# LayerNorm, patch attention and a two-layer windowed-attention transformer, added to input

A Trainium2 kernel in raw Bass, and a series of changes to it. Each change is traced through the code, then its result is given.

The input is normalized token by token, transposed into `xin`, and passed through a patch attention over the first 520 tokens that fills the front of `x_patch` in seven trips. Two transformer layers follow: each walks 16 tiles of 128 tokens with `over_tiles`, doing shifted-token projection, normalized and rotated queries and keys, windowed softmax attention and a residual into `x1`, then a LayerNorm and a gated feed-forward over four spans of 512 columns. The tensor engine does matmuls and transposes into eight PSUM banks, the scalar engine exponentials, logarithms, Gelu and copies, the vector engine reductions and elementwise work, and gpsimd the staging, shifting and probability scaling. Tiles alternate between two parity buffers such as `k_t`, `q_diag` and `v_tok`. Each engine runs its own program, and named semaphores with counts computed from the tile number n order them.

## The inputs

The reference program's inputs, by name, type and shape:

~~~text
L0_attn_x: float32 [1, 2048, 128]
L0_attn_Wqkv: float32 [384, 128]
L0_attn_Wout: float32 [128, 128]
L0_attn_bout: float32 [128]
L0_ffn_wqkv: float32 [2, 128, 1536]
L0_ffn_q_scale: float32 [2, 64]
L0_ffn_k_scale: float32 [2, 64]
L0_ffn_wo: float32 [2, 512, 128]
L0_ffn_ln_g: float32 [2, 128]
L0_ffn_ln_b: float32 [2, 128]
L0_ffn_w1: float32 [2, 128, 682]
L0_ffn_b1: float32 [2, 682]
L0_ffn_w2: float32 [2, 341, 128]
L0_ffn_b2: float32 [2, 128]
~~~

## The kernel

This version passes the check below.

~~~python
from contextlib import ExitStack
import numpy as np
import concourse.bass as bass
import concourse.mybir as mybir
from concourse.alu_op_type import AluOpType as ALU
F32 = mybir.dt.float32
BF16 = mybir.dt.bfloat16
ACT = mybir.ActivationFunctionType
AX = mybir.AxisListType
P = 128
N = 2048
DIM = 128
TILES = N // P
LAYERS = 2
HEADS, DH = 8, 64
HALF = DH // 2
INNER = HEADS * DH
WINDOW = 64
CHUNKS = INNER // P
QK_SCALE = 8.0
HID = int(DIM * 4 * 2 / 3)
HID_PARTS = [(0, 128), (128, 128), (256, HID - 256)]
LN_EPS = 1e-5
WIDE = 512
SPANS = N // WIDE
MASKED = -1e30
PATCH, SHIFT = 20, 2
BLOCK = PATCH * SHIFT
PATCH_BLOCKS = 13
PATCHED = PATCH_BLOCKS * BLOCK
A_HEADS, A_DH = 16, 8
A_SCALE = A_DH ** -0.5
A_STEP = 2 * BLOCK
A_STEPS = -(-PATCHED // A_STEP)
A_WIN = 112
QUADS = 4
LN_SHIFT = 2.0 ** 16
LN_UNSHIFT = float(np.log(2.0 ** 8))
NORM_FLOOR_SQ = 1e-24
def constants():
    half_idx = np.arange(0, DH, 2, dtype=np.float32)
    inv_freq = (1.0 / 10000.0 ** (half_idx / DH)).astype(np.float32)
    t = np.arange(N, dtype=np.float32)
    freqs = (t[:, None] * inv_freq[None, :]).astype(np.float32).astype(np.float64)
    base = (half_idx.astype(np.float64) + 0.4 * DH) / (1.4 * DH)
    scale = base[None, :] ** ((t.astype(np.float64)[:, None] - N // 2) / (WINDOW // 2))
    cos, sin = np.cos(freqs), np.sin(freqs)
    def table(parts):
        full = np.stack([np.concatenate(x, 1) for x in parts], 1).astype(np.float32)
        return np.ascontiguousarray(full.reshape(TILES, P, 2, DH).transpose(1, 0, 2, 3))
    qs, ks = scale * QK_SCALE, 1.0 / scale
    cos_t = table([(cos * qs, cos * qs), (cos * ks, cos * ks)])
    sin_t = table([(sin * qs, -sin * qs), (sin * ks, -sin * ks)])
    ident = np.eye(P, dtype=np.float32)
    i = np.arange(P)[:, None] % WINDOW
    j = np.arange(2 * WINDOW)[None, :]
    usual = np.where((j >= i) & (j <= i + WINDOW), 0.0, MASKED)
    first = np.where((j >= WINDOW) & (j <= i + WINDOW), 0.0, MASKED)
    mask = np.stack([np.tile(usual, (1, 4)), np.concatenate([first, usual] * 2, 1)], 1)
    center = ident - 1.0 / P
    mean = np.full((P, P), 1.0 / P, np.float32)
    head_of = (np.arange(P)[:, None] % 32) // A_DH == np.arange(4)[None, :]
    key_head = np.arange(4 * PATCH) // PATCH
    value_head = (np.arange(P) % 32) // A_DH
    value_mask = np.zeros((P, P), np.float32)
    value_mask[:4 * PATCH] = key_head[:, None] == value_head[None, :]
    small = np.concatenate([ident, center, mean, value_mask, head_of], 1).astype(np.float32)
    import ml_dtypes
    masks = np.concatenate([ident, mask.reshape(P, -1)], 1).astype(ml_dtypes.bfloat16)
    return {"cos_t": cos_t, "sin_t": sin_t, "small": small, "masks": masks}
def pack_vectors(ffn_b1, ffn_ln_g, ffn_ln_b, ffn_b2, attn_bout):
    b1 = np.zeros((LAYERS, 2, 3 * P), np.float32)
    b1[:, :, :HID] = np.reshape(ffn_b1, (LAYERS, 2, HID))
    rows = [b1.reshape(12, P), ffn_ln_g, ffn_ln_b, ffn_b2, np.reshape(attn_bout, (1, P))]
    return np.concatenate([np.asarray(r) for r in rows], 0).T
def after(eng, sem, count):
    if not isinstance(count, int) or count > 0:
        eng.wait_ge(sem, count)
def over_tiles(eng, layer, start, step):
    n0 = layer * TILES
    start(n0, 0, 0)
    step(n0, 0, 0, True, False)
    step(n0 + 1, 1, 1, False, False)
    with eng.Fori(1, TILES // 2 - 1) as i:
        step(i * 2 + n0, i * 2, 0, False, False)
        step(i * 2 + (n0 + 1), i * 2 + 1, 1, False, False)
    step(n0 + TILES - 2, TILES - 2, 0, False, False)
    step(n0 + TILES - 1, TILES - 1, 1, False, True)
def cols(start, size):
    return slice(start, start + size) if isinstance(start, int) else bass.ds(start, size)
def build(nc, x, a_wqkv_t, a_wout_t, wqkv, q_scale, k_scale, wo, w1, w2, vectors_d,
          cos_d, sin_d, small_d, masks_d, out):
    ctx = ExitStack()
    with ctx:
        def sb(name, shape, dt=F32):
            return ctx.enter_context(nc.sbuf_tensor(name, shape, dt))
        def sem(name):
            return ctx.enter_context(nc.semaphore(name))
        small = sb("small", [P, 4 * P + 4])
        ident, center_w, mean_w = small[:, 0:P], small[:, P:2 * P], small[:, 2 * P:3 * P]
        value_mask, head_mask = small[:, 3 * P:4 * P], small[:, 4 * P:4 * P + 4]
        masks = sb("masks", [P, P + 2 * WIDE], BF16)
        ident_bf, usual_mask, first_mask = masks[:, 0:P], masks[:, P:P + WIDE], masks[:, P + WIDE:]
        cos_raw = sb("cos_raw", [P, TILES, 2, DH])
        sin_raw = sb("sin_raw", [P, TILES, 2, DH])
        cos_w = sb("cos_w", [P, TILES, 2, DH])
        sin_w = sb("sin_w", [P, TILES, 2, DH])
        qk_scale = sb("qk_scale", [P, LAYERS, 2, DH])
        a_wqkv_s = sb("a_wqkv_s", [P, 3 * DIM])
        a_wout_s = sb("a_wout_s", [P, DIM])
        wqkv_s = sb("wqkv_s", [P, LAYERS, 3 * INNER])
        wo_s = sb("wo_s", [P, LAYERS, CHUNKS, DIM])
        w1_s = sb("w1_s", [P, LAYERS, 2 * HID])
        w2_s = sb("w2_s", [P, LAYERS, 3, DIM])
        vectors = sb("vectors", [P, 19])
        b1_s = vectors[:, 0:12].rearrange("p (l a c) -> p l a c", l=LAYERS, a=2)
        vec_s = vectors[:, 12:19]
        b2_out = sb("b2_out", [P, 1])
        eps_s = sb("eps_s", [P, 2])
        x_raw = sb("x_raw", [P, TILES, DIM])
        xn_tok = sb("xn_tok", [P, TILES, DIM])
        stats = sb("stats", [P, TILES, 6])
        mv = sb("mv", [P, TILES, 2])
        ln0 = sb("ln0", [P, TILES])
        rstd0 = sb("rstd0", [P, TILES])
        xin = sb("xin", [P, 1 + N])
        x1 = sb("x1", [P, N])
        x1_shift = sb("x1_shift", [P, 1 + N])
        x_patch = sb("x_patch", [P, N])
        hn = xn_tok[:].rearrange("p t d -> p (t d)")
        stage = [sb(f"stage{i}", [P, P]) for i in range(2)]
        sq = sb("sq", [P, 2 * INNER])
        ss = sb("ss", [P, 2 * HEADS])
        ssc = sb("ssc", [P, 2 * HEADS])
        lnss = sb("lnss", [P, 2 * HEADS])
        rnorm = sb("rnorm", [P, 2 * HEADS])
        qkn = sb("qkn", [P, 2 * INNER])
        rot1 = sb("rot1", [P, 2 * INNER])
        rot2 = sb("rot2", [P, 2 * INNER])
        q_diag = [sb(f"q_diag{i}", [P, CHUNKS, 2, P]) for i in range(2)]
        k_t = [sb(f"k_t{i}", [P, CHUNKS, WINDOW + P]) for i in range(2)]
        v_tok = [sb(f"v_tok{i}", [P, INNER]) for i in range(2)]
        v_off = [sb(f"v_off{i}", [P, INNER]) for i in range(2)]
        neg_max = sb("neg_max", [P, 8])
        row_sum = sb("row_sum", [P, 8])
        row_inv = sb("row_inv", [P, 8])
        probs = sb("probs", [P, 8, P])
        probs_n = sb("probs_n", [P, 8, P])
        probs_t = sb("probs_t", [P, 8, P])
        o_t = sb("o_t", [P, INNER])
        ln_sq = [sb(f"ln_sq{i}", [P, WIDE]) for i in range(2)]
        ln_log = [sb(f"ln_log{i}", [P, WIDE]) for i in range(2)]
        ln_rstd = [sb(f"ln_rstd{i}", [P, WIDE]) for i in range(2)]
        gelu_s = [sb(f"gelu{i}", [P, WIDE]) for i in range(2)]
        hh = sb("hh", [P, 3, WIDE])
        sum_t = sb("sum_t", [P, WIDE])
        out_s = sb("out_s", [P, WIDE])
        a_x = sb("a_x", [P, A_WIN])
        a_rep = sb("a_rep", [P, 4, 4, PATCH])
        a_q = sb("a_q", [P, A_WIN])
        a_k = sb("a_k", [P, 4, A_WIN])
        a_v = sb("a_v", [4 * PATCH, 4, DIM])
        a_max = sb("a_max", [P, A_HEADS])
        a_dif = sb("a_dif", [P, A_HEADS, PATCH])
        a_p = sb("a_p", [P, A_HEADS, PATCH])
        a_sum = sb("a_sum", [P, A_HEADS])
        a_inv = sb("a_inv", [P, A_HEADS])
        a_pn = sb("a_pn", [P, A_HEADS, PATCH])
        a_pt = sb("a_pt", [4 * PATCH, WIDE])
        a_o = sb("a_o", [P, DIM])
        ps = ctx.enter_context(nc.psum_tensor("ps", [P, 8 * WIDE], F32))
        def bank(b, n=1):
            return ps[:, b * WIDE:(b + n) * WIDE]
        qk_ps = bank(0, 2)
        v_ps = bank(2)
        s_ps = [bank(3), bank(4)]
        ot_ps = bank(5)
        y_ps = bank(6)
        cen_ps = [bank(0), bank(1)]
        var_ps = [bank(2), bank(3)]
        gate_ps = [bank(0), bank(1)]
        lin_ps = [bank(2), bank(3)]
        ffn_ps = bank(4)
        tr_ps = bank(5)
        a_s = bank(0, 4).rearrange("p (g c) -> p g c", g=4)[:, :, 0:4 * PATCH]
        a_q_ps = bank(4)[:, 0:A_WIN]
        a_k_ps = bank(5)[:, 0:A_WIN]
        a_vr = bank(6)
        a_tp = bank(4)
        a_op = bank(7)
        t0_ps = [bank(0), bank(1)]
        x_in = sem("x_in")
        const_in = sem("const_in")
        aw_in = sem("aw_in")
        tab_in = sem("tab_in")
        w_in = sem("w_in")
        fw_in = sem("fw_in")
        zeroed = sem("zeroed")
        stat_done = sem("stat_done")
        mv_done = sem("mv_done")
        ln0_done = sem("ln0_done")
        rstd0_done = sem("rstd0_done")
        xn_done = sem("xn_done")
        xn_tr = sem("xn_tr")
        xin0_done = sem("xin0_done")
        a_staged = sem("a_staged")
        a_qk_done = sem("a_qk_done")
        a_vr_done = sem("a_vr_done")
        a_q_done = sem("a_q_done")
        a_k_done = sem("a_k_done")
        a_v_done = sem("a_v_done")
        a_s_done = sem("a_s_done")
        a_max_done = sem("a_max_done")
        a_dif_done = sem("a_dif_done")
        a_p_done = sem("a_p_done")
        a_sum_done = sem("a_sum_done")
        a_inv_done = sem("a_inv_done")
        a_pn_done = sem("a_pn_done")
        a_tp_done = sem("a_tp_done")
        a_pt_done = sem("a_pt_done")
        a_op_done = sem("a_op_done")
        a_o_done = sem("a_o_done")
        a_ot_done = sem("a_ot_done")
        a_out_done = sem("a_out_done")
        patch_done = sem("patch_done")
        tables_done = sem("tables_done")
        staged = sem("staged")
        qk_ready = sem("qk_ready")
        v_ready = sem("v_ready")
        sq_done = sem("sq_done")
        ss_done = sem("ss_done")
        lnss_done = sem("lnss_done")
        rnorm_done = sem("rnorm_done")
        qkn_done = sem("qkn_done")
        rot_done = sem("rot_done")
        qkt_ready = sem("qkt_ready")
        qkt_evac = sem("qkt_evac")
        v_evac = sem("v_evac")
        v_off_in = sem("v_off_in")
        s_ready = sem("s_ready")
        max_done = sem("max_done")
        probs_done = sem("probs_done")
        inv_done = sem("inv_done")
        probs_n_done = sem("probs_n_done")
        pt_ready = sem("pt_ready")
        pt_evac = sem("pt_evac")
        ot_ready = sem("ot_ready")
        ot_evac = sem("ot_evac")
        y_ready = sem("y_ready")
        x1_done = sem("x1_done")
        x1_shifted = sem("x1_shifted")
        cen_ready = sem("cen_ready")
        ln_sq_done = sem("ln_sq_done")
        var_ready = sem("var_ready")
        ln_log_done = sem("ln_log_done")
        ln_rstd_done = sem("ln_rstd_done")
        hn_scaled = sem("hn_scaled")
        hn_done = sem("hn_done")
        gate_ready = sem("gate_ready")
        lin_ready = sem("lin_ready")
        gelu_done = sem("gelu_done")
        hh_done = sem("hh_done")
        ffn_ready = sem("ffn_ready")
        x2_done = sem("x2_done")
        tr_ready = sem("tr_ready")
        out_done = sem("out_done")
        stored = sem("stored")
        block = ctx.enter_context(nc.Block())
        @block.sync
        def _(sp):
            sp.dma_start(x_raw[:], x.rearrange("a (t p) d -> p (a t) d", p=P)).then_inc(x_in, 16)
            sp.dma_start(small[:], small_d).then_inc(const_in, 16)
            sp.dma_start(masks[:], masks_d).then_inc(const_in, 16)
            sp.dma_start(a_wqkv_s[:], a_wqkv_t).then_inc(aw_in, 16)
            sp.dma_start(cos_raw[:], cos_d).then_inc(tab_in, 16)
            sp.dma_start(sin_raw[:], sin_d).then_inc(tab_in, 16)
            for part, scale in enumerate((q_scale, k_scale)):
                sp.dma_start(qk_scale[:, :, part, :], scale.partition_broadcast(P)).then_inc(tab_in, 16)
            sp.dma_start(wqkv_s[:], wqkv.rearrange("l p n -> p l n")).then_inc(w_in, 16)
            sp.dma_start(wo_s[:], wo.rearrange("l (c p) n -> p l c n", p=P)).then_inc(w_in, 16)
            sp.dma_start(w1_s[:], w1.rearrange("l p n -> p l n")).then_inc(fw_in, 16)
            sp.dma_start(a_wout_s[:], a_wout_t).then_inc(fw_in, 16)
            for c, (at, size) in enumerate(HID_PARTS):
                sp.dma_start(w2_s[0:size, :, c, :],
                             w2[:, at:at + size, :].rearrange("l p n -> p l n")).then_inc(fw_in, 16)
            sp.dma_start(vectors[:], vectors_d).then_inc(fw_in, 16)
            def shift_values(n, parity):
                after(sp, v_evac, n + 1)
                sp.dma_start(v_off[parity][0:WINDOW, :], v_tok[1 - parity][WINDOW:P, :]).then_inc(v_off_in, 16)
                sp.dma_start(v_off[parity][WINDOW:P, :], v_tok[parity][0:WINDOW, :]).then_inc(v_off_in, 16)
            def start(n, t, parity):
                shift_values(n, parity)
            def step(n, t, parity, first, last):
                if not last:
                    shift_values(n + 1, 1 - parity)
            sp.wait_ge(zeroed, 5)
            for layer in range(LAYERS):
                over_tiles(sp, layer, start, step)
            for j in range(SPANS):
                sp.wait_ge(out_done, j + 1)
                sp.dma_start(out[0, cols(j * WIDE, WIDE), :].rearrange("(q p) d -> p q d", p=P),
                             out_s[:].rearrange("p (q d) -> p q d", q=4)).then_inc(stored, 16)
            sp.wait_ge(stored, 16 * SPANS)
        @block.gpsimd
        def _(pool):
            pool.memset(xin[:, 0:1], 0.0).then_inc(zeroed, 1)
            pool.memset(x1_shift[:, 0:1], 0.0).then_inc(zeroed, 1)
            pool.memset(v_tok[1][:], 0.0).then_inc(zeroed, 1)
            pool.memset(k_t[0][:], 0.0).then_inc(zeroed, 1)
            pool.memset(eps_s[:, 0:1], LN_EPS).then_inc(zeroed, 1)
            pool.memset(eps_s[:, 1:2], LN_UNSHIFT).then_inc(zeroed, 1)
            for parity in range(2):
                pool.memset(q_diag[parity][:], 0.0).then_inc(zeroed, 1)
            def make_stage(layer, n, t, parity, own_done):
                after(pool, probs_n_done, own_done)
                after(pool, v_ready, n - 1)
                pool.tensor_copy(stage[parity][0:64, :], xin[0:64, cols(t * P + 1, P)]).then_inc(staged, 1)
                pool.tensor_copy(stage[parity][64:P, :], xin[64:P, cols(t * P, P)]).then_inc(staged, 1)
            def normalize(n, g, own_done):
                after(pool, staged, own_done)
                after(pool, x1_shifted, 2 * n)
                after(pool, inv_done, 2 * n + (g + 1))
                after(pool, pt_ready, 2 * n + (g - 1))
                pool.tensor_tensor(probs_n[:, 4 * g:4 * g + 4, :], probs[:, 4 * g:4 * g + 4, :],
                                   row_inv[:, 4 * g:4 * g + 4].unsqueeze(2).broadcast_to([P, 4, P]),
                                   ALU.mult).then_inc(probs_n_done, 1)
            def shift_x1(n, t):
                after(pool, x1_done, n + 1)
                pool.tensor_copy(x1_shift[0:64, cols(t * P, P)], x1[0:64, cols(t * P, P)]).then_inc(x1_shifted, 1)
                pool.tensor_copy(x1_shift[64:P, cols(t * P + 1, P)], x1[64:P, cols(t * P, P)]).then_inc(x1_shifted, 1)
            for layer in range(LAYERS):
                if layer == 0:
                    pool.wait_ge(xin0_done, SPANS)
                else:
                    pool.wait_ge(x2_done, SPANS)
                def start(n, t, parity):
                    make_stage(layer, n, t, parity, 2 * n)
                    make_stage(layer, n + 1, t + 1, 1 - parity, 2 * n)
                def step(n, t, parity, first, last):
                    for g in range(2):
                        normalize(n, g, 2 * n + (2 if last else 4))
                    if not (isinstance(t, int) and t + 2 >= TILES):
                        make_stage(layer, n + 2, t + 2, parity, 2 * n + 2)
                    else:
                        pool.wait_ge(probs_n_done, 2 * n + 2)
                    shift_x1(n, t)
                over_tiles(pool, layer, start, step)
        @block.tensor
        def _(pe):
            pe.wait_ge(const_in, 32)
            for g in range(SPANS):
                pe.wait_ge(xn_done, 4 * g + 4)
                if g >= 2:
                    pe.wait_ge(xin0_done, g - 1)
                for q in range(4):
                    mm = pe.transpose(t0_ps[g % 2][:, q * P:(q + 1) * P], xn_tok[:, 4 * g + q, :], ident)
                mm.then_inc(xn_tr, 1)
            pe.wait_ge(aw_in, 16)
            pe.wait_ge(xin0_done, SPANS)
            with pe.Fori(0, A_STEPS) as it:
                after(pe, a_staged, 3 * it + 3)
                pe.matmul(a_q_ps, a_wqkv_s[:, 0:DIM], a_x[:], start=True, stop=True)
                pe.matmul(a_k_ps, a_wqkv_s[:, DIM:2 * DIM], a_x[:],
                          start=True, stop=True).then_inc(a_qk_done, 1)
                after(pe, a_q_done, it + 1)
                after(pe, a_k_done, it + 1)
                for j in range(4):
                    mm = pe.matmul(a_vr[0:4 * PATCH, j * DIM:(j + 1) * DIM],
                                   a_rep[:, j, :, :].rearrange("p r i -> p (r i)"),
                                   a_wqkv_s[:, 2 * DIM:3 * DIM], start=True, stop=True)
                mm.then_inc(a_vr_done, 1)
                for j in range(4):
                    at = BLOCK * (j // 2) + j % 2
                    for g in range(QUADS):
                        mm = pe.matmul(a_s[32 * j:32 * j + 32, g, :],
                                       a_q[32 * g:32 * g + 32, at:at + 63:SHIFT],
                                       a_k[32 * g:32 * g + 32, :, at:at + BLOCK - 1:SHIFT],
                                       start=True, stop=True)
                mm.then_inc(a_s_done, 1)
                after(pe, a_pn_done, it + 1)
                for g in range(QUADS):
                    mm = pe.transpose(a_tp[0:4 * PATCH, g * P:(g + 1) * P],
                                      a_pn[:, 4 * g:4 * g + 4, :].rearrange("p h k -> p (h k)"), ident)
                mm.then_inc(a_tp_done, 1)
                after(pe, a_pt_done, it + 1)
                after(pe, a_v_done, it + 1)
                for j in range(4):
                    for g in range(QUADS):
                        mm = pe.matmul(a_op[32 * j:32 * j + 32, 32 * g:32 * g + 32],
                                       a_pt[:, g * P + 32 * j:g * P + 32 * j + 32],
                                       a_v[:, j, 32 * g:32 * g + 32], start=True, stop=True)
                mm.then_inc(a_op_done, 1)
                after(pe, a_o_done, it + 1)
                pe.transpose(a_op[:, P:2 * P], a_o[:], ident).then_inc(a_ot_done, 1)
            pe.wait_ge(a_out_done, A_STEPS)
            pe.wait_ge(w_in, 32)
            for layer in range(LAYERS):
                def project(n, parity):
                    after(pe, staged, 2 * n + 2)
                    after(pe, qkt_evac, 4 * n)
                    pe.matmul(qk_ps[:, 0:INNER], stage[parity][:], wqkv_s[:, layer, 0:INNER],
                              start=True, stop=True)
                    pe.matmul(qk_ps[:, INNER:], stage[parity][:], wqkv_s[:, layer, INNER:2 * INNER],
                              start=True, stop=True).then_inc(qk_ready, 1)
                    after(pe, v_evac, n)
                    pe.matmul(v_ps, stage[parity][:], wqkv_s[:, layer, 2 * INNER:],
                              start=True, stop=True).then_inc(v_ready, 1)
                def turn(n):
                    after(pe, rot_done, 3 * n + 3)
                    for part in range(2):
                        for c in range(CHUNKS):
                            at = part * INNER + c * P
                            pe.matmul(qk_ps[:, at:at + P], rot1[:, at:at + P], ident,
                                      start=True, stop=False, is_transpose=True)
                            mm = pe.matmul(qk_ps[:, at:at + P], rot2[:, at:at + P], ident,
                                           start=False, stop=True, is_transpose=True)
                        mm.then_inc(qkt_ready, 1)
                def scores(n, parity, g, first):
                    after(pe, qkt_evac, 4 * n + 4)
                    after(pe, pt_evac, 2 * n + (g - 1))
                    pe.matmul(s_ps[g], ident_bf, first_mask if first else usual_mask,
                              start=True, stop=False, skip_group_check=True)
                    for cw in range(4):
                        c, w = 2 * g + cw // 2, cw % 2
                        mm = pe.matmul(s_ps[g][:, cw * P:(cw + 1) * P], q_diag[parity][:, c, w, :],
                                       k_t[parity][:, c, w * WINDOW:w * WINDOW + P],
                                       start=False, stop=True, skip_group_check=True)
                    mm.then_inc(s_ready, 1)
                def turn_probs(n, g):
                    after(pe, probs_n_done, 2 * n + (g + 1))
                    for cw in range(4):
                        mm = pe.transpose(s_ps[g][:, cw * P:(cw + 1) * P], probs_n[:, 4 * g + cw, :], ident)
                    mm.then_inc(pt_ready, 1)
                def weigh_values(n, parity, g):
                    after(pe, pt_evac, 2 * n + (g + 1))
                    if g == 0:
                        after(pe, v_off_in, 32 * n + 32)
                        after(pe, ot_evac, n)
                    for cw in range(4):
                        c, w = 2 * g + cw // 2, cw % 2
                        v = (v_off if w == 0 else v_tok)[parity]
                        for h in range(2):
                            head = (2 * c + h) * DH
                            mm = pe.matmul(ot_ps[64 * h:64 * h + 64, c * P + w * WINDOW:c * P + (w + 1) * WINDOW],
                                           v[:, head:head + DH],
                                           probs_t[:, 4 * g + cw, h * WINDOW:(h + 1) * WINDOW],
                                           start=True, stop=True)
                    if g == 1:
                        mm.then_inc(ot_ready, 1)
                def project_out(n):
                    after(pe, ot_evac, n + 1)
                    after(pe, x1_done, n)
                    for c in range(CHUNKS):
                        mm = pe.matmul(y_ps[:, 0:P], wo_s[:, layer, c, :], o_t[:, c * P:(c + 1) * P],
                                       start=(c == 0), stop=(c == CHUNKS - 1))
                    mm.then_inc(y_ready, 1)
                def start(n, t, parity):
                    project(n, parity)
                    turn(n)
                def step(n, t, parity, first, last):
                    scores(n, parity, 0, first)
                    scores(n, parity, 1, first)
                    if not last:
                        project(n + 1, 1 - parity)
                    turn_probs(n, 0)
                    turn_probs(n, 1)
                    weigh_values(n, parity, 0)
                    if not last:
                        turn(n + 1)
                    weigh_values(n, parity, 1)
                    project_out(n)
                over_tiles(pe, layer, start, step)
                pe.wait_ge(x1_shifted, 2 * TILES * (layer + 1))
                def centered(j):
                    jj = SPANS * layer + j
                    after(pe, hn_scaled, jj - 1)
                    pe.matmul(cen_ps[j % 2], center_w, x1_shift[:, j * WIDE:(j + 1) * WIDE],
                              start=True, stop=True).then_inc(cen_ready, 1)
                centered(0)
                for j in range(SPANS):
                    jj = SPANS * layer + j
                    if j + 1 < SPANS:
                        centered(j + 1)
                    after(pe, ln_sq_done, jj + 1)
                    after(pe, ln_log_done, jj - 1)
                    pe.matmul(var_ps[j % 2], mean_w, ln_sq[j % 2][:], start=True, stop=True).then_inc(var_ready, 1)
                if layer == 0:
                    pe.wait_ge(fw_in, 16 * 6)
                pe.wait_ge(hn_done, SPANS * (layer + 1))
                if layer == LAYERS - 1:
                    pe.wait_ge(patch_done, 1)
                with pe.Fori(0, SPANS) as j:
                    jj = j + SPANS * layer
                    for c, (at, size) in enumerate(HID_PARTS):
                        after(pe, hh_done, 3 * jj if c < 2 else 3 * jj + 1)
                        pe.matmul(gate_ps[c % 2][0:size, :], w1_s[:, layer, HID + at:HID + at + size],
                                  hn[:, cols(j * WIDE, WIDE)], start=True, stop=True).then_inc(gate_ready, 1)
                        pe.matmul(lin_ps[c % 2][0:size, :], w1_s[:, layer, at:at + size],
                                  hn[:, cols(j * WIDE, WIDE)], start=True, stop=True).then_inc(lin_ready, 1)
                    after(pe, x2_done, jj)
                    if layer == LAYERS - 1:
                        pe.matmul(ffn_ps, a_wout_s[:], x_patch[:, cols(j * WIDE, WIDE)], start=True, stop=False)
                    for c, (at, size) in enumerate(HID_PARTS):
                        after(pe, hh_done, 3 * jj + (c + 1))
                        mm = pe.matmul(ffn_ps, w2_s[0:size, layer, c, :], hh[0:size, c, :],
                                       start=(c == 0 and layer < LAYERS - 1), stop=(c == 2))
                    mm.then_inc(ffn_ready, 1)
                    if layer == LAYERS - 1:
                        after(pe, x2_done, jj + 1)
                        after(pe, out_done, j)
                        for q in range(4):
                            mm = pe.transpose(tr_ps[:, q * P:(q + 1) * P], sum_t[:, q * P:(q + 1) * P], ident)
                        mm.then_inc(tr_ready, 1)
        @block.scalar
        def _(act):
            act.preload_act_table_set("natural_log_exp_and_others")
            act.wait_ge(zeroed, 8)
            act.wait_ge(mv_done, TILES)
            act.activation(ln0[:], mv[:, :, 1], ACT.Ln, bias=eps_s[:, 0:1]).then_inc(ln0_done, 1)
            act.wait_ge(ln0_done, 1)
            act.activation(rstd0[:], ln0[:], ACT.Exp, scale=-0.5).then_inc(rstd0_done, 1)
            for g in range(SPANS):
                act.wait_ge(xn_tr, g + 1)
                act.copy(xin[:, 1 + g * WIDE:1 + (g + 1) * WIDE], t0_ps[g % 2]).then_inc(xin0_done, 1)
            with act.Fori(0, A_STEPS) as it:
                after(act, a_qk_done, it + 1)
                act.mul(a_q[:], a_q_ps, A_SCALE).then_inc(a_q_done, 1)
                after(act, a_dif_done, it + 1)
                act.activation(a_p[:], a_dif[:], ACT.Exp).then_inc(a_p_done, 1)
                after(act, a_tp_done, it + 1)
                act.copy(a_pt[:], a_tp[0:4 * PATCH, :]).then_inc(a_pt_done, 1)
            for layer in range(LAYERS):
                def norms(n):
                    after(act, qk_ready, n + 1)
                    act.activation(sq[:], qk_ps, ACT.Square).then_inc(sq_done, 1)
                def inverse_norms(n):
                    after(act, ss_done, 2 * n + 2)
                    act.activation(lnss[:], ssc[:], ACT.Ln, scale=LN_SHIFT).then_inc(lnss_done, 1)
                    after(act, lnss_done, n + 1)
                    act.activation(rnorm[:], lnss[:], ACT.Exp, scale=-0.5, bias=eps_s[:, 1:2]).then_inc(rnorm_done, 1)
                def take_v(n, parity):
                    after(act, v_ready, n + 1)
                    after(act, v_off_in, 32 * n)
                    act.copy(v_tok[parity][:], v_ps).then_inc(v_evac, 1)
                def take_qk(n, parity, layers_last=False):
                    after(act, qkt_ready, 2 * n + 1)
                    for h in range(2):
                        rows = slice(64 * h, 64 * h + 64)
                        act.copy(q_diag[parity][rows, :, :, 64 * h:64 * h + 64].rearrange("p c w q -> p (c w) q"),
                                 qk_ps[rows, 0:INNER].rearrange("p (cw q) -> p cw q", q=WINDOW)
                                 ).then_inc(qkt_evac, 1)
                    after(act, qkt_ready, 2 * n + 2)
                    k_new = qk_ps[:, INNER:].rearrange("p (c k) -> p c k", c=CHUNKS)
                    act.copy(k_t[parity][:, :, WINDOW:], k_new).then_inc(qkt_evac, 1)
                    if layers_last:
                        act.memzero(k_t[1 - parity][:, :, 0:WINDOW]).then_inc(qkt_evac, 1)
                    else:
                        act.copy(k_t[1 - parity][:, :, 0:WINDOW], k_new[:, :, WINDOW:]).then_inc(qkt_evac, 1)
                def exps(n, g):
                    after(act, max_done, 2 * n + (g + 1))
                    after(act, probs_n_done, 2 * n + (g - 1))
                    for cw in range(4):
                        k = 4 * g + cw
                        e = act.activation(probs[:, k, :], s_ps[g][:, cw * P:(cw + 1) * P], ACT.Exp,
                                           bias=neg_max[:, k:k + 1], accum_out=row_sum[:, k:k + 1])
                    e.then_inc(probs_done, 1)
                def take_o(n):
                    after(act, ot_ready, n + 1)
                    after(act, y_ready, n)
                    act.copy(o_t[:], ot_ps).then_inc(ot_evac, 1)
                def start(n, t, parity):
                    norms(n)
                    inverse_norms(n)
                    take_v(n, parity)
                    take_qk(n, parity)
                def step(n, t, parity, first, last):
                    exps(n, 0)
                    if not last:
                        norms(n + 1)
                    exps(n, 1)
                    if not last:
                        inverse_norms(n + 1)
                        take_v(n + 1, 1 - parity)
                        take_qk(n + 1, 1 - parity, isinstance(t, int) and t + 2 == TILES)
                    take_o(n)
                over_tiles(act, layer, start, step)
                def variance(j):
                    jj = SPANS * layer + j
                    after(act, cen_ready, jj + 1)
                    act.activation(ln_sq[j % 2][:], cen_ps[j % 2], ACT.Square).then_inc(ln_sq_done, 1)
                variance(0)
                for j in range(SPANS):
                    jj = SPANS * layer + j
                    if j + 1 < SPANS:
                        variance(j + 1)
                    after(act, var_ready, jj + 1)
                    act.activation(ln_log[j % 2][:], var_ps[j % 2], ACT.Ln, bias=eps_s[:, 0:1]).then_inc(ln_log_done, 1)
                    after(act, ln_log_done, jj + 1)
                    after(act, hn_scaled, jj - 1)
                    act.activation(ln_rstd[j % 2][:], ln_log[j % 2][:], ACT.Exp, scale=-0.5).then_inc(ln_rstd_done, 1)
                if layer == 0:
                    act.wait_ge(fw_in, 16 * 6)
                with act.Fori(0, SPANS) as j:
                    jj = j + SPANS * layer
                    for c, (at, size) in enumerate(HID_PARTS):
                        after(act, gate_ready, 3 * jj + (c + 1))
                        after(act, hh_done, 3 * jj if c < 2 else 3 * jj + 1)
                        act.activation(gelu_s[c % 2][0:size, :], gate_ps[c % 2][0:size, :], ACT.Gelu,
                                       bias=b1_s[0:size, layer, 1, c:c + 1]).then_inc(gelu_done, 1)
        @block.vector
        def _(dve):
            dve.wait_ge(x_in, 16)
            for t in range(TILES):
                dve.bn_stats(stats[:, t, :], x_raw[:, t, :]).then_inc(stat_done, 1)
            for t in range(TILES):
                dve.wait_ge(stat_done, t + 1)
                dve.bn_aggr(mv[:, t, :], stats[:, t, :]).then_inc(mv_done, 1)
            dve.wait_ge(rstd0_done, 1)
            for t in range(TILES):
                dve.tensor_scalar(xn_tok[:, t, :], x_raw[:, t, :], mv[:, t, 0:1], rstd0[:, t:t + 1],
                                  ALU.subtract, ALU.mult).then_inc(xn_done, 1)
            dve.wait_ge(xin0_done, SPANS)
            with dve.Fori(0, A_STEPS) as it:
                after(dve, a_ot_done, it)
                dve.tensor_copy(a_x[:], xin[:, cols(it * A_STEP + 1, A_WIN)]).then_inc(a_staged, 1)
                after(dve, a_staged, 3 * it + 1)
                for s in range(SHIFT):
                    of = a_x[:, 0:A_STEP].rearrange("p (b i s) -> p b i s", b=2, s=SHIFT)[:, :, :, s]
                    dve.tensor_copy(a_rep[:].rearrange("p (b s) r i -> p b s r i", s=SHIFT)[:, :, s],
                                    of.unsqueeze(2).broadcast_to([P, 2, 4, PATCH])).then_inc(a_staged, 1)
                after(dve, a_qk_done, it + 1)
                dve.tensor_tensor(a_k[:], a_k_ps.unsqueeze(1).broadcast_to([P, 4, A_WIN]),
                                  head_mask.unsqueeze(2).broadcast_to([P, 4, A_WIN]),
                                  ALU.mult).then_inc(a_k_done, 1)
                after(dve, a_vr_done, it + 1)
                dve.tensor_tensor(a_v[:], a_vr[0:4 * PATCH, :].rearrange("p (j d) -> p j d", j=4),
                                  value_mask[0:4 * PATCH, :].unsqueeze(1).broadcast_to([4 * PATCH, 4, DIM]),
                                  ALU.mult).then_inc(a_v_done, 1)
                after(dve, a_s_done, it + 1)
                s4 = a_s.rearrange("p g (h k) -> p g h k", h=4)
                dve.tensor_reduce(a_max[:], s4, AX.X, ALU.max).then_inc(a_max_done, 1)
                after(dve, a_max_done, it + 1)
                dve.tensor_tensor(a_dif[:].rearrange("p (g h) k -> p g h k", g=4), s4,
                                  a_max[:].rearrange("p (g h) -> p g h", g=4).unsqueeze(3)
                                  .broadcast_to([P, 4, 4, PATCH]), ALU.subtract).then_inc(a_dif_done, 1)
                after(dve, a_p_done, it + 1)
                dve.reduce_sum(a_sum[:], a_p[:], AX.X).then_inc(a_sum_done, 1)
                after(dve, a_sum_done, it + 1)
                dve.reciprocal(a_inv[:], a_sum[:]).then_inc(a_inv_done, 1)
                after(dve, a_inv_done, it + 1)
                dve.tensor_tensor(a_pn[:], a_p[:], a_inv[:].unsqueeze(2).broadcast_to([P, A_HEADS, PATCH]),
                                  ALU.mult).then_inc(a_pn_done, 1)
                after(dve, a_op_done, it + 1)
                dve.tensor_copy(a_o[:], a_op[:, 0:DIM]).then_inc(a_o_done, 1)
                after(dve, a_ot_done, it + 1)
                for s in range(SHIFT):
                    to = x_patch[:, cols(it * A_STEP, A_STEP)].rearrange("p (b i s) -> p b i s", b=2, s=SHIFT)
                    of = a_op[:, P:2 * P].rearrange("p (b s i) -> p b s i", b=2, s=SHIFT)
                    o = dve.tensor_copy(to[:, :, :, s], of[:, :, s, 0:PATCH])
                o.then_inc(a_out_done, 1)
            dve.wait_ge(a_out_done, A_STEPS)
            dve.tensor_copy(x_patch[:, PATCHED:N], xin[:, 1 + PATCHED:1 + N]).then_inc(patch_done, 1)
            dve.wait_ge(tab_in, 64)
            for layer in range(LAYERS):
                after(dve, rot_done, 3 * TILES * layer)
                for raw, table in ((cos_raw, cos_w), (sin_raw, sin_w)):
                    for part in range(2):
                        dve.tensor_tensor(table[:, :, part, :], raw[:, :, part, :],
                                          qk_scale[:, layer, part, :].unsqueeze(1).broadcast_to([P, TILES, DH]),
                                          ALU.mult).then_inc(tables_done, 1)
                dve.wait_ge(tables_done, 4 * (layer + 1))
                def sum_squares(n):
                    after(dve, sq_done, n + 1)
                    dve.reduce_sum(ss[:], sq[:].rearrange("p (h d) -> p h d", d=DH), AX.X).then_inc(ss_done, 1)
                    after(dve, ss_done, 2 * n + 1)
                    dve.tensor_scalar(ssc[:], ss[:], NORM_FLOOR_SQ, None, ALU.max).then_inc(ss_done, 1)
                def unit(n):
                    after(dve, rnorm_done, n + 1)
                    after(dve, rot_done, 3 * n)
                    dve.tensor_tensor(qkn[:].rearrange("p (h d) -> p h d", d=DH),
                                      qk_ps.rearrange("p (h d) -> p h d", d=DH),
                                      rnorm[:].unsqueeze(2).broadcast_to([P, 2 * HEADS, DH]),
                                      ALU.mult).then_inc(qkn_done, 1)
                def rotate_cos(n, t):
                    after(dve, qkn_done, n + 1)
                    after(dve, qkt_ready, 2 * n)
                    cos = cos_w[:, cols(t, 1), :, :].rearrange("p a b d -> p (a b) d")
                    dve.tensor_tensor(rot1[:].rearrange("p (a h d) -> p a h d", a=2, d=DH),
                                      qkn[:].rearrange("p (a h d) -> p a h d", a=2, d=DH),
                                      cos.unsqueeze(2).broadcast_to([P, 2, HEADS, DH]),
                                      ALU.mult).then_inc(rot_done, 1)
                def rotate_sin(n, t):
                    for half in range(2):
                        of, to = half * HALF, (1 - half) * HALF
                        sin = sin_w[:, cols(t, 1), :, of:of + HALF].rearrange("p a b d -> p (a b) d")
                        dve.tensor_tensor(rot2[:].rearrange("p (a h d) -> p a h d", a=2, d=DH)[:, :, :, to:to + HALF],
                                          qkn[:].rearrange("p (a h d) -> p a h d", a=2, d=DH)[:, :, :, of:of + HALF],
                                          sin.unsqueeze(2).broadcast_to([P, 2, HEADS, HALF]),
                                          ALU.mult).then_inc(rot_done, 1)
                def maxima(n, g):
                    after(dve, s_ready, 2 * n + (g + 1))
                    dve.tensor_reduce(neg_max[:, 4 * g:4 * g + 4], s_ps[g].rearrange("p (c k) -> p c k", c=4),
                                      AX.X, ALU.max, negate=True).then_inc(max_done, 1)
                def invert(n, g):
                    after(dve, probs_done, 2 * n + (g + 1))
                    dve.reciprocal(row_inv[:, 4 * g:4 * g + 4], row_sum[:, 4 * g:4 * g + 4]).then_inc(inv_done, 1)
                def take_probs(n, g):
                    after(dve, pt_ready, 2 * n + (g + 1))
                    after(dve, ot_ready, n)
                    dve.tensor_copy(probs_t[:, 4 * g:4 * g + 4, :],
                                    s_ps[g].rearrange("p (c k) -> p c k", c=4)).then_inc(pt_evac, 1)
                def residual(n, t):
                    after(dve, y_ready, n + 1)
                    dve.tensor_tensor(x1[:, cols(t * P, P)], y_ps[:, 0:P], xin[:, cols(t * P + 1, P)],
                                      ALU.add).then_inc(x1_done, 1)
                def start(n, t, parity):
                    sum_squares(n)
                    unit(n)
                    rotate_cos(n, t)
                    rotate_sin(n, t)
                def step(n, t, parity, first, last):
                    maxima(n, 0)
                    maxima(n, 1)
                    invert(n, 0)
                    if not last:
                        sum_squares(n + 1)
                    invert(n, 1)
                    take_probs(n, 0)
                    if not last:
                        unit(n + 1)
                    take_probs(n, 1)
                    if not last:
                        rotate_cos(n + 1, t + 1)
                        rotate_sin(n + 1, t + 1)
                    residual(n, t)
                over_tiles(dve, layer, start, step)
                if layer == 0:
                    dve.wait_ge(fw_in, 16 * 6)
                for j in range(SPANS):
                    jj = SPANS * layer + j
                    span = slice(j * WIDE, (j + 1) * WIDE)
                    after(dve, ln_rstd_done, jj + 1)
                    dve.tensor_tensor(hn[:, span], cen_ps[j % 2], ln_rstd[j % 2][:], ALU.mult).then_inc(hn_scaled, 1)
                    after(dve, hn_scaled, jj + 1)
                    dve.tensor_scalar(hn[:, span], hn[:, span], vec_s[:, layer:layer + 1],
                                      vec_s[:, 2 + layer:3 + layer], ALU.mult, ALU.add).then_inc(hn_done, 1)
                if layer == LAYERS - 1:
                    dve.tensor_tensor(b2_out[:], vec_s[:, 5:6], vec_s[:, 6:7], ALU.add).then_inc(tables_done, 1)
                    dve.wait_ge(tables_done, 4 * LAYERS + 1)
                with dve.Fori(0, SPANS) as j:
                    jj = j + SPANS * layer
                    for c, (at, size) in enumerate(HID_PARTS):
                        after(dve, gelu_done, 3 * jj + (c + 1))
                        after(dve, lin_ready, 3 * jj + (c + 1))
                        after(dve, ffn_ready, jj)
                        dve.scalar_tensor_tensor(hh[0:size, c, :], lin_ps[c % 2][0:size, :],
                                                 b1_s[0:size, layer, 0, c:c + 1], gelu_s[c % 2][0:size, :],
                                                 ALU.add, ALU.mult).then_inc(hh_done, 1)
                    after(dve, ffn_ready, jj + 1)
                    if layer < LAYERS - 1:
                        dve.scalar_tensor_tensor(xin[:, cols(j * WIDE + 1, WIDE)], ffn_ps,
                                                 vec_s[:, 4 + layer:5 + layer], x1[:, cols(j * WIDE, WIDE)],
                                                 ALU.add, ALU.add).then_inc(x2_done, 1)
                    else:
                        dve.scalar_tensor_tensor(sum_t[:], ffn_ps, b2_out[:], x1[:, cols(j * WIDE, WIDE)],
                                                 ALU.add, ALU.add).then_inc(x2_done, 1)
                        after(dve, tr_ready, j + 1)
                        after(dve, stored, 16 * j)
                        dve.tensor_tensor(out_s[:], tr_ps,
                                          x_raw[:].rearrange("p t d -> p (t d)")[:, cols(j * WIDE, WIDE)],
                                          ALU.add).then_inc(out_done, 1)
def kernel(**inputs):
    import concourse.bacc as bacc
    from concourse.bass_utils import run_bass_kernel_spmd
    named = {
        "x": inputs["L0_attn_x"],
        "a_wqkv_t": np.transpose(inputs["L0_attn_Wqkv"]),
        "a_wout_t": np.transpose(inputs["L0_attn_Wout"]),
        "wqkv": inputs["L0_ffn_wqkv"],
        "q_scale": inputs["L0_ffn_q_scale"],
        "k_scale": inputs["L0_ffn_k_scale"],
        "wo": inputs["L0_ffn_wo"],
        "w1": inputs["L0_ffn_w1"],
        "w2": inputs["L0_ffn_w2"],
        "vectors": pack_vectors(**{k: inputs["L0_" + k] for k in
                                   ("ffn_b1", "ffn_ln_g", "ffn_ln_b", "ffn_b2", "attn_bout")}),
        **constants(),
    }
    nc = bacc.Bacc("TRN2", target_bir_lowering=False, num_devices=1)
    arrays, args = {}, []
    for name, a in named.items():
        a = np.ascontiguousarray(a)
        arrays[f"in_{name}"] = a
        args.append(nc.dram_tensor(f"in_{name}", a.shape, mybir.dt.from_np(a.dtype), kind="ExternalInput").ap())
    out = nc.dram_tensor("out", (1, N, DIM), F32, kind="ExternalOutput").ap()
    build(nc, *args, out)
    r = run_bass_kernel_spmd(nc, [arrays], core_ids=[0])
    return r.results[0]["out"]
~~~

## The check

Each version is built for the chip and then run in the instruction-level simulator with its race detector on. The run must end, and the outputs must be finite and agree with the reference within bounds. A version can fail by a data race (a PSUM bank conflict among them), a semaphore race, a deadlock, NaN or inf, wrong values, a read of memory that it has not written, or a refusal by the build. The simulator fills memory that was never written with NaN and refuses most reads of bytes that still belong to an earlier tile.

## Change 1, to the kernel above

~~~diff
--- before.py
+++ after.py
@@ -65,8 +65,7 @@
     value_mask = np.zeros((P, P), np.float32)
     value_mask[:4 * PATCH] = key_head[:, None] == value_head[None, :]
     small = np.concatenate([ident, center, mean, value_mask, head_of], 1).astype(np.float32)
-    import ml_dtypes
-    masks = np.concatenate([ident, mask.reshape(P, -1)], 1).astype(ml_dtypes.bfloat16)
+    masks = np.concatenate([ident, mask.reshape(P, -1)], 1).astype(np.float32)
     return {"cos_t": cos_t, "sin_t": sin_t, "small": small, "masks": masks}
 def pack_vectors(ffn_b1, ffn_ln_g, ffn_ln_b, ffn_b2, attn_bout):
     b1 = np.zeros((LAYERS, 2, 3 * P), np.float32)
@@ -125,6 +124,7 @@
         rstd0 = sb("rstd0", [P, TILES])
         xin = sb("xin", [P, 1 + N])
         x1 = sb("x1", [P, N])
+        masks_f = x1[:, 0:P + 2 * WIDE]
         x1_shift = sb("x1_shift", [P, 1 + N])
         x_patch = sb("x_patch", [P, N])
         hn = xn_tok[:].rearrange("p t d -> p (t d)")
@@ -224,6 +224,7 @@
         a_out_done = sem("a_out_done")
         patch_done = sem("patch_done")
         tables_done = sem("tables_done")
+        masks_done = sem("masks_done")
         staged = sem("staged")
         qk_ready = sem("qk_ready")
         v_ready = sem("v_ready")
@@ -270,7 +271,7 @@
         def _(sp):
             sp.dma_start(x_raw[:], x.rearrange("a (t p) d -> p (a t) d", p=P)).then_inc(x_in, 16)
             sp.dma_start(small[:], small_d).then_inc(const_in, 16)
-            sp.dma_start(masks[:], masks_d).then_inc(const_in, 16)
+            sp.dma_start(masks_f, masks_d).then_inc(const_in, 16)
             sp.dma_start(a_wqkv_s[:], a_wqkv_t).then_inc(aw_in, 16)
             sp.dma_start(cos_raw[:], cos_d).then_inc(tab_in, 16)
             sp.dma_start(sin_raw[:], sin_d).then_inc(tab_in, 16)
@@ -394,6 +395,7 @@
                 pe.transpose(a_op[:, P:2 * P], a_o[:], ident).then_inc(a_ot_done, 1)
             pe.wait_ge(a_out_done, A_STEPS)
             pe.wait_ge(w_in, 32)
+            pe.wait_ge(masks_done, 1)
             for layer in range(LAYERS):
                 def project(n, parity):
                     after(pe, staged, 2 * n + 2)
@@ -530,6 +532,8 @@
                 after(act, a_tp_done, it + 1)
                 act.copy(a_pt[:], a_tp[0:4 * PATCH, :]).then_inc(a_pt_done, 1)
             for layer in range(LAYERS):
+                if layer:
+                    act.preload_act_table_set("natural_log_exp_and_others")
                 def norms(n):
                     after(act, qk_ready, n + 1)
                     act.activation(sq[:], qk_ps, ACT.Square).then_inc(sq_done, 1)
@@ -598,6 +602,7 @@
                     after(act, ln_log_done, jj + 1)
                     after(act, hn_scaled, jj - 1)
                     act.activation(ln_rstd[j % 2][:], ln_log[j % 2][:], ACT.Exp, scale=-0.5).then_inc(ln_rstd_done, 1)
+                act.preload_act_table_set("gelu_and_others")
                 if layer == 0:
                     act.wait_ge(fw_in, 16 * 6)
                 with act.Fori(0, SPANS) as j:
@@ -619,6 +624,8 @@
             for t in range(TILES):
                 dve.tensor_scalar(xn_tok[:, t, :], x_raw[:, t, :], mv[:, t, 0:1], rstd0[:, t:t + 1],
                                   ALU.subtract, ALU.mult).then_inc(xn_done, 1)
+            dve.wait_ge(const_in, 32)
+            dve.tensor_copy(masks[:], masks_f).then_inc(masks_done, 1)
             dve.wait_ge(xin0_done, SPANS)
             with dve.Fori(0, A_STEPS) as it:
                 after(dve, a_ot_done, it)
~~~

The mask table is now loaded as float32 into the front of x1 and cast by dve into masks under masks_done, and act gains explicit table-set preloads around the Gelu loop. Two things are to be checked: whether the cast has read masks_f before residual first writes x1, and whether each preloaded set holds every function that runs until the next preload.

The load fills columns 0 to 1151 of `x1`, float32 on both sides. It and the load of `small` are the only increments of `const_in`, 16 each, so `dve.wait_ge(const_in, 32)` passes once both have landed. The copy into `masks` then raises `masks_done`. `residual` is the only writer of `x1` after that load, and it waits for `y_ready`. `project_out` raises `y_ready` on the tensor engine, behind `pe.wait_ge(masks_done, 1)`. Copy, `masks_done`, `y_ready`, `residual` is a chain of semaphores, so the read precedes the first overwrite. The same wait stands ahead of `scores`, the only reader of `masks`.

On act, `natural_log_exp_and_others` holds both Ln and Exp; besides these, Square, copies, a scaling and a zero fill run up to the end of layer 0's `ln_rstd`. After `gelu_and_others` only `ACT.Gelu` runs, and `if layer:` brings the first set back before layer 1's `norms`. Copies are filler in every set, and the build puts a load before any activation whose function is absent. The preloads carry no semaphore, so no count moves and both places hold.

Verdict: it passes the check.

Result: the version passed the check.

## Change 2, on top of change 1

~~~diff
--- before.py
+++ after.py
@@ -395,7 +395,6 @@
                 pe.transpose(a_op[:, P:2 * P], a_o[:], ident).then_inc(a_ot_done, 1)
             pe.wait_ge(a_out_done, A_STEPS)
             pe.wait_ge(w_in, 32)
-            pe.wait_ge(masks_done, 1)
             for layer in range(LAYERS):
                 def project(n, parity):
                     after(pe, staged, 2 * n + 2)
~~~

The tensor engine no longer waits for masks_done before its layer loop. Two things are to be checked: whether a_out_done reaching A_STEPS guarantees that the earlier dve.tensor_copy into masks has completed before scores reads ident_bf and the masks, and whether residual's first write to x1 still follows that copy's read of masks_f.

`dve.tensor_copy(masks[:], masks_f)` stands in the vector program ahead of `with dve.Fori(0, A_STEPS) as it:`. That loop makes 7 trips of 13 vector instructions, and the last of each trip raises `a_out_done`. When `pe.wait_ge(a_out_done, A_STEPS)` passes, the 91st instruction behind the copy has completed. The Trainium skill, VectorE: DVE Perf Modes, says the pipe flush between operations is no data fence by itself, but that one intervening operation already removes the stale read it measured. Its queue is strict FIFO, and 90 operations lie between here. The copy has therefore written `masks` before the layer loop starts, and `scores` reads finished `ident_bf`, `first_mask` and `usual_mask`.

`residual` first writes `x1` in layer 0's tile 0, after `y_ready` reaches 1. `project_out` raises that on the tensor engine, behind the same wait for 7. The chain copy, `a_out_done`, `y_ready`, `residual` puts the write of `x1` after the read of `masks_f`. `masks_done` is still raised once and no engine waits on it, which blocks nothing.

Verdict: it passes the check.

Result: the version passed the check.

## Change 3, to the kernel above

~~~diff
--- before.py
+++ after.py
@@ -513,7 +513,6 @@
                         mm.then_inc(tr_ready, 1)
         @block.scalar
         def _(act):
-            act.preload_act_table_set("natural_log_exp_and_others")
             act.wait_ge(zeroed, 8)
             act.wait_ge(mv_done, TILES)
             act.activation(ln0[:], mv[:, :, 1], ACT.Ln, bias=eps_s[:, 0:1]).then_inc(ln0_done, 1)
~~~

The explicit preload of natural_log_exp_and_others at the head of the scalar program is removed. Two things are to be checked: whether a table set holding ACT.Ln is active when the first activation writes ln0, and whether the set active on entry to each act.Fori, and on its back edge, holds every function in the loop body.

The removed line touches no buffer and has no `.then_inc`, so no wait loses an increment. The first function on act is `ACT.Ln` into `ln0`, behind `act.wait_ge(mv_done, TILES)`. The Trainium skill, ScalarE: Activation LUTs, says a pass of the compiler back end puts a table load before every activation that needs one. With no set requested earlier, this Ln needs one and gets it, so `ln0` is computed from a set that holds Ln.

The `act.Fori(0, A_STEPS)` body runs `act.mul`, one `ACT.Exp` and `act.copy`. The `rstd0` activation before it is also Exp, so entry and back edge agree. The loop in `over_tiles` runs Square, Ln, Exp and copies; a table load is put before every activation that needs one, so each trip finds what its body needs. The feed-forward `act.Fori(0, SPANS)` body contains only `ACT.Gelu`, three per trip, which gets its own load. Layer 1's Ln after that loop gets one again. Every activation meets its own table.

Verdict: it passes the check.

Result: the version passed the check.

## Change 4, on top of change 1

~~~diff
--- before.py
+++ after.py
@@ -532,8 +532,6 @@
                 after(act, a_tp_done, it + 1)
                 act.copy(a_pt[:], a_tp[0:4 * PATCH, :]).then_inc(a_pt_done, 1)
             for layer in range(LAYERS):
-                if layer:
-                    act.preload_act_table_set("natural_log_exp_and_others")
                 def norms(n):
                     after(act, qk_ready, n + 1)
                     act.activation(sq[:], qk_ps, ACT.Square).then_inc(sq_done, 1)
~~~

The preload of natural_log_exp_and_others at the start of the second layer is removed, while the gelu_and_others preload stays. Two things are to be checked: whether a set holding ACT.Ln and ACT.Exp is active when the second layer runs inverse_norms and exps, and whether the set active entering the Fori of over_tiles, and on its back edge, serves its body.

Layer 0 ends on act with `act.Fori(0, SPANS)`: 4 trips of three `ACT.Gelu`, under `gelu_and_others`. Layer 1 then starts with `norms(16)`, a Square, and `inverse_norms(16)`, which runs `ACT.Ln` into `lnss` and `ACT.Exp` into `rnorm`. The Gelu set is a separate one from the set that carries Ln and Exp. The build's placement pass puts a load before an activation whose function is missing, so `lnss` and `rnorm` get their tables without the removed line. `exps` runs the same Exp. The preload raised no semaphore, so `lnss_done` and `rnorm_done` count one per tile as their waits require.

`over_tiles` runs `start` and two `step` calls ahead of its loop, so Ln and Exp have both executed before entry. The loop makes 6 trips of two tiles, each with Exp, Square, Ln and copies. No `ACT.Gelu` stands in it, and a load is put before any activation whose function is missing, so each trip finds what its body needs. Gelu returns only after `ln_rstd`, behind `act.preload_act_table_set("gelu_and_others")`. Both places hold.

Verdict: it passes the check.

Result: the version passed the check.
